# A change to a kernel

A Trainium2 kernel in raw Bass. Each change is traced through the code before it is run; then its result is given, and at the end why.

## The inputs

From the reference program:

~~~python
kernel_name = 'mk_adj_preln_d4_adj_128_d39bb3'
~~~

The reference program's inputs, by name, type and shape:

~~~text
x: float32 [8192, 128]
adj: float32 [8192, 8192]
L0_gnn_t: float32 [1]
L0_gnn_alpha: float32 [1]
L0_gnn_W: float32 [128, 128]
L0_gnn_b: float32 [128]
L1_gnn_W: float32 [128, 128]
L2_gnn_W: float32 [128, 128]
L2_gnn_b: float32 [128]
L3_gnn_W: float32 [128, 128]
L3_gnn_b: float32 [128]
~~~

## The kernel

This version passes the check below. Parts that the changes do not touch are left out, as marked.

~~~python
import concourse.bass as bass
from concourse import mybir
from contextlib import ExitStack
P = 128
TPG = 4
GROUP = TPG * P
PIECE = 512
SLOTS = 4
TOPK = 32
PREFIX = 64
NEAR = 4
ROUNDS_ALL = TOPK // 8
# ... lines 13 to 17 left out
NAT = 4
CT = 4
SGG = 2
LN_EPS = 1e-5
# ... lines 22 to 29 left out
AX = mybir.AxisListType
# ... lines 31 to 33 left out
class Steps:
    def __init__(self, engine, semaphore, carrier):
        self.engine, self.semaphore, self.carrier = engine, semaphore, carrier
# ... lines 37 to 39 left out
    def mark(self, instruction):
        instruction.then_inc(self.semaphore, 1)
        self.k += 1
        return self.k
    def settle(self, k=None, tell=None):
        self.engine.wait_ge(self.semaphore, self.value(self.k if k is None else k))
        if tell is not None:
            self.engine.sem_inc(tell, 1)
        elif self.turn is not None:
            self.engine.sem_inc(self.carrier, 1)
    def link(self, instruction, tell=None):
        self.mark(instruction)
        self.settle(tell=tell)
# ... lines 53 to 57 left out
def build(nc, x, adj, alpha, w0, b0, w1, w2, b2, w3, b3, out):
    N = x.shape[0]
    NT = N // P
    NG = NT // TPG
# ... lines 62 to 73 left out
    PREPS = [(0, 3), (3, 6), (6, 9), (9, 12), (12, 16)]
# ... lines 75 to 77 left out
    NKEY = 3
    KROWS = 2
# ... lines 80 to 82 left out
    x_v = x.rearrange("(t p) f -> p t f", p=P)
# ... lines 84 to 93 left out
    with ctx:
# ... lines 95 to 98 left out
        def sem(name):
            return ctx.enter_context(nc.semaphore(name))
        X = sb("X", [P, NT, P])
        HB = sb("HB", [P, NT, ROW])
        H = HB[:, :, 0:P]
        GR = sb("GR", [P, NT, ROW])
        G = GR[:, :, 0:P]
        AGG = H
        D = sb("D", [P, 9 * 1024])
        PIECES = sb("PIECES", [P, max(SLOTS * TPG * PIECE, N)])
        ATS = sb("ATS", [P, NAT, 2 * GROUP])
        AT = [ATS[:, i, :] for i in range(NAT)]
        HT = sb("HT", [P, 2, GROUP])
        agg4 = sb("agg4", [P, TPG, P])
        wnat = agg4[:, 0:2, :]
# ... lines 114 to 116 left out
        ident = sb("ident", [P, P])
        W = [sb(f"W{i}", [P, P]) for i in range(4)]
        bias = sb("bias", [P, 3, P])
        alph = sb("alph", [P, 2])
# ... lines 121 to 140 left out
        sm = sb("sm", [P, 14, NT])
# ... lines 142 to 149 left out
        nothing = sb("nothing", [P, FAR_OWN])
# ... lines 151 to 163 left out
        SQ = D[:, 0:N].rearrange("p (t f) -> p t f", f=P)
# ... lines 165 to 180 left out
        KEPT = 2 * GROUP // P
        far_kept = HT[:, :, :].rearrange("p b x -> p (b x)").rearrange("p (k f) -> p k f", f=P)
        gmax, pmax = agg4[:, 0, :], agg4[:, 1, :]
        part_max = [gmax, pmax, W[0][:, :]]
# ... lines 185 to 204 left out
        KEY = [part(TPG * PIECE).rearrange("p (r x) -> p r x", r=TPG) for _ in range(NKEY)]
        psT = [pb(f"psT{i}", [P, 2 * GROUP]) for i in range(2)]
        psU = pb("psU", [P, 2 * GROUP])
        psA, psN = psU[:, 0:GROUP], psU[:, GROUP:2 * GROUP]
        psX = pb("psX", [P, GROUP])
        psY = pb("psY", [P, GROUP])
        halves = [psN, psA]
        scratch = [0]
        def narrow(n):
            scratch[0] += n
            assert scratch[0] <= psY.shape[1]
            return psY[:, scratch[0] - n:scratch[0]]
# ... lines 217 to 226 left out
        banks = [[psT[i][:, 0:GROUP], psT[i][:, GROUP:2 * GROUP], (psA, psN)[i]] for i in range(2)]
# ... lines 228 to 232 left out
        def opens(r):
            return any(r == first for first, _ in SPANS)
        def closes(r):
# ... lines 236 to 245 stand in the diff
        act_step = sem("act_step")
        piece_loaded = [sem(f"piece_loaded{i}") for i in range(SLOTS)]
        pass_ready = sem("pass_ready")
# ... lines 249 to 260 left out
        ctl_ready = sem("ctl_ready")
        row_loaded = sem("row_loaded")
        row_used = sem("row_used")
# ... lines 264 to 274 stand in the diff
        squared = sem("squared")
        sums_squared = sem("sums_squared")
        h2_ready = sem("h2_ready")
# ... lines 278 to 295 left out
        extra_constants = sem("extra_constants")
# ... lines 297 to 304 left out
        own_added = sem("own_added")
        out_scaled = sem("out_scaled")
        out_taken = sem("out_taken")
# ... lines 308 to 314 stand in the diff
        def pause(count):
            for _ in range(count):
                yield
        FULL_N = 16 * (OWN_N + NEAR_POOL)
        PIECES_L1 = NSG * NP
        def prep_rows(first, end):
            return sm[:, :, 0:(end - first) * TPG] if end == NG else smp[:, :, 0:(end - first) * TPG]
        def tiles_of(A, g):
            return A[:, bass.ds(g * TPG, TPG)]
        def loaded(q):
# ... lines 325 to 338 stand in the diff
                with sp.If(any_general > 0):
                    with sp.Fori(0, NT) as t:
                        general = sp.value_load(CTL[0:1, 2, bass.ds(t, 1)], min_val=0, max_val=1)
                        sp.wait_ge(row_used, t + 1)
                        sp.sem_inc(carrier["sp"], 1)
# ... lines 344 to 347 left out
            def store_pairs(n):
                for K in (2 * n, 2 * n + 1):
                    sp.wait_ge(pair_copied, K + 1)
                    sp.dma_start(turned[K // NP, K % NP, :, :], AT[K % NAT]).then_inc(pair_stored[K % NAT], 16)
# ... lines 352 to 378 left out
            for k in range(2):
                sp.wait_ge(x_done, k + 1)
                sp.dma_start(out_v[:, HALF[k], :], X[:, HALF[k], :]).then_inc(s_out, 16)
            sp.wait_ge(s_out, 32)
        @block.gpsimd
        def _(pool):
            pool.memset(ident[:, :], 0.0).then_inc(s_ident, 1)
            pool.wait_ge(s_ident, 1)
            pool.affine_select(out=ident[:, :], in_=ident[:, :], compare_op=ALU.not_equal, fill=1.0,
# ... lines 388 to 393 left out
                      allow_small_or_imprecise_dtypes=True).then_inc(ident_ready, 1)
            pool.memset(nothing[:, :], float(PREFIX)).then_inc(extra_constants, 1)
            pool.memset(IDXG[:, :, :], PREFIX).then_inc(extra_constants, 1)
# ... lines 397 to 402 stand in the diff
            pool.iota(row_base, [[STRIDE, TPG]], base=-PREFIX, channel_multiplier=0,
                      allow_small_or_imprecise_dtypes=True).then_inc(pick_constants, 1)
            pool.iota(cbase, [[PIECE, NPC], [STRIDE, TPG]], base=0, channel_multiplier=0,
# ... lines 406 to 416 left out
            def gather(slot, rows, index, done, inc):
                pool.indirect_dma_start(slot, None, rows, bass.IndirectOffsetOnAxis(ap=index, axis=0)).then_inc(done, inc)
            def own_gathers(ring, rows, index, done):
                for k in range(ring.shape[1]):
                    gather(ring[:, k, :], rows, index[:, k:k + 1], done, 16)
            def pool_gathers(ring, rows, index, n, cuts, done):
                def leaf(count):
                    most = ring.shape[1]
                    for k in range(count):
                        share = most * (k + 1) // count - most * k // count
                        gather(ring[:, k, :], rows, index[:, k:k + 1], done, 16 * share)
# ... lines 428 to 432 left out
                with pool.Else():
                    pool_gathers(ring, rows, index, n, cuts[1:], done)
# ... lines 435 to 438 left out
            with pool.Fori(0, NG // 2) as i:
                for par in range(2):
                    n = pool.value_load(CTL[0:1, 0, bass.ds(i * 2 + par, 1)], min_val=1, max_val=NEAR_POOL)
                    pool.wait_ge(idx_staged, i * 2 + (par + 1))
                    pool.sem_inc(carrier["pool"], 1)
# ... lines 444 to 448 left out
            with pool.If(any_general > 0):
                with pool.Fori(0, NT) as t:
                    pool.wait_ge(extra_staged, t + 1)
                    pool.sem_inc(carrier["pool"], 1)
                    for k in range(TOPK):
                        gather(extra[:, k, :], table, idx_extra[:, k:k + 1], extra_gathered[k % 2], 16)
                    for i in range(2):
                        pool.wait_ge(extra_gathered[i], t * (8 * TOPK) + 8 * TOPK)
                        pool.sem_inc(carrier["pool"], 1)
                pool.wait_ge(extra_reduced, NT)
            with pool.Fori(0, NG // 2) as i:
                for par in range(2):
                    n = pool.value_load(CTL[0:1, 1, bass.ds(i * 2 + par, 1)], min_val=1, max_val=FAR_POOL)
                    pool.wait_ge(idx_staged, i * 2 + (NG + par + 1))
                    pool.sem_inc(carrier["pool"], 1)
                    own_gathers(far_own[par], table, idx_own[par], far_own_gathered[par])
                    pool.wait_ge(far_pool_free, i * 2 + (par + 1))
                    pool.sem_inc(carrier["pool"], 1)
                    pool_gathers(far_pools[par], table, idx_pool[par], n, FAR_CUTS, far_pool_gathered[par])
        @block.tensor
        def _(pe):
            pe.wait_ge(s_load, LOADS)
# ... lines 471 to 492 stand in the diff
                    pe.wait_ge(piece_loaded[n % SLOTS], 16 * (n // SLOTS + 1))
                if K >= 2:
                    pe.wait_ge(pair_copied, K - 1)
                for b in range(2):
                    x0 = h * 2 * P + b * P
                    for r in range(TPG):
                        last = nc.tensor.transpose(psT[h][:, b * GROUP + r * P:b * GROUP + (r + 1) * P],
                                                   pieces[n % SLOTS][:, r, x0:x0 + P], ident[:, :])
                last.then_inc(pair_transposed, 1)
            def add_pair(K):
# ... lines 503 to 506 left out
                for b in range(2):
                    j = 2 * k + b
                    for r in range(TPG):
                        last = nc.tensor.matmul(sum4(r), AT[K % NAT][:, b * GROUP + r * P:b * GROUP + (r + 1) * P],
                                                HB[:, j, :], start=(j == 0 and r % 2 == 0),
                                                stop=(j == NT - 1 and r % 2 == 1))
                last.then_inc(pair_used, 1)
            def turn_h1(u, b):
# ... lines 515 to 519 left out
                for r in range(TPG):
                    last = nc.tensor.transpose(psX[:, r * P:(r + 1) * P], G[:, u * TPG + r, :], ident[:, :])
                last.then_inc(pj_turned, 1)
            def project_h1(u, b):
                pe.wait_ge(pj_copied, u + 1)
                if u:
                    pe.wait_ge(pj_taken, u)
                for r in range(TPG):
                    last = nc.tensor.matmul((psX if b < len(PREPS) - 1 else psY)[:, r * P:(r + 1) * P], HT[:, u % 2, r * P:(r + 1) * P], W[1][:, :],
# ... lines 529 to 536 stand in the diff
                    add_pair(K)
                    for b, (first, end) in enumerate(PREPS[:-1]):
                        turned_from = end * NP + 20 + 2 * (end - first)
# ... lines 540 to 544 left out
            def turn_h2(u):
                pe.wait_ge(h2_ready, u + 1)
                pe.wait_ge(pj_copied, UNITS + u)
                for r in range(TPG):
                    last = nc.tensor.transpose(psX[:, r * P:(r + 1) * P], AGG[:, u * TPG + r, :], ident[:, :])
                last.then_inc(pj_turned, 1)
            def project_h2(u):
# ... lines 552 to 555 left out
                for r in range(TPG):
                    last = nc.tensor.matmul(psY[:, r * P:(r + 1) * P], HT[:, u % 2, r * P:(r + 1) * P], W[2][:, :],
                                            start=True, stop=True)
                last.then_inc(pj_out, 1)
            def turn_prefix():
                pe.wait_ge(pj_taken, UNITS + 1)
                pe.wait_ge(pj_copied, UNITS + SGG)
                nc.tensor.transpose(psX[:, 0:PREFIX], AGG[0:PREFIX, 0, :], ident[0:PREFIX, 0:PREFIX])\
                    .then_inc(prefix_t, 1)
            def turn_prefix_back():
                pe.wait_ge(pj_taken, UNITS + SGG)
                pe.wait_ge(prefix_scanned, 1)
                nc.tensor.transpose(psY[0:PREFIX, P:2 * P], pfx[:, 1, :], ident[:, :]).then_inc(prefix_n, 1)
            def turned_pass():
                pe.wait_ge(pair_copied, PAIRS)
                pe.wait_ge(agg_copied, NG)
                for s in range(NSG):
                    for k in range(NP):
# ... lines 574 to 577 left out
                        if s == 0:
                            for b, (first, _) in enumerate(PREPS):
                                if 2 * k == first * TPG:
                                    pe.wait_ge(g_ready, b + 1)
                        for b in range(2):
                            j = 2 * k + b
                            for r in range(TSG):
                                last = nc.tensor.matmul(acc(s % 2, r), block_of(q % SLOTS, b, r),
                                                        GR[:, j, :], start=(j == 0 and opens(r)),
                                                        stop=(j == NT - 1 and closes(r)))
                        last.then_inc(piece_multiplied, 1)
# ... lines 589 to 609 left out
            def chunk_products():
                with pe.Fori(0, CHUNKS // 2) as i:
                    for par in range(2):
                        pe.wait_ge(tiles_made, i * (2 * CT) + (par + 1) * CT)
                        pe.sem_inc(carrier["pe"], 1)
                        with pe.Fori(0, NSG // 2) as j:
                            for h in range(2):
                                pe.wait_ge(sums_added, i * (2 * NSG) + j * 2 + (par * NSG + h + 1))
                                for kk in range(2):
# ... lines 619 to 621 left out
                                    for b in range(2):
                                        jj = 2 * kk + b
                                        for r in range(TSG):
                                            last = nc.tensor.matmul(acc(h, r), block_of(slot, b, r),
                                                                    Hc[par][:, jj, :], start=(jj == 0 and opens(r)),
                                                                    stop=(jj == CT - 1 and closes(r)))
                                    last.then_inc(piece_multiplied, 1)
            def project_out():
                for u in range(NG):
                    pe.wait_ge(out_scaled, u // (NG // 2) + 1)
                    pe.wait_ge(pj_copied, 2 * UNITS + u)
                    for r in range(TPG):
                        last = nc.tensor.transpose(psT[u % 2][:, r * P:(r + 1) * P], AGG[:, u * TPG + r, :],
                                                   ident[:, :])
                    last.then_inc(pj_turned, 1)
                    pe.wait_ge(pj_copied, 2 * UNITS + u + 1)
                    if u >= 2:
                        pe.wait_ge(out_taken, u - 1)
                    for r in range(TPG):
                        last = nc.tensor.matmul(halves[u % 2][:, r * P:(r + 1) * P],
# ... lines 642 to 651 stand in the diff
            project_out()
        @block.scalar
        def _(act):
            st = Steps(act, act_step, carrier["act"])
            asked = [0]
            def wait_job():
                asked[0] += 1
                act.wait_ge(for_act, asked[0])
# ... lines 660 to 673 stand in the diff
                    act.wait_ge(pair_used, K - NAT + 1)
                    act.wait_ge(pair_stored[K % NAT], 16 * (K // NAT))
                nc.scalar.activation(AT[K % NAT], psT[K % 2][:, :], ACT.Copy).then_inc(pair_copied, 1)
            def mask(K):
                n, rows = K // 2, slice(K % 2 * KROWS, (K % 2 + 1) * KROWS)
# ... lines 679 to 681 left out
                nc.scalar.activation(KEY[n % NKEY][:, rows, :], pieces[n % SLOTS][:, rows, :], ACT.Sign)\
                    .then_inc(masked, 1)
            def copy_sums(g):
# ... lines 685 to 687 left out
                for h in range(2):
                    t = g * TPG + 2 * h
                    nc.scalar.activation(RS[:, t:t + 2], sum4_rows(h)[:, :, P], ACT.Copy)
                    last = nc.scalar.activation(agg4[:, 2 * h:2 * h + 2, :], sum4_rows(h)[:, :, 0:P], ACT.Copy,
                                                scale=alph[:, 0:1])
                last.then_inc(agg_copied, 1)
            def prepare(first, end):
                tiles = range(first * TPG, end * TPG)
                ts = slice(first * TPG, end * TPG)
                def square(row, t):
                    st.mark(nc.scalar.activation(junk_tile, G[:, t, :], ACT.Square, accum_out=sm[:, row, t:t + 1]))
                    st.settle()
# ... lines 700 to 705 left out
                st.settle()
                nc.scalar.activation(sm[:, 1, ts], sm[:, 0, ts], ACT.Sqrt, scale=1.0 / P, bias=eps_col[:, :])\
                    .then_inc(from_act, 1)
                yield from pause(9)
                wait_job()
                for t in tiles:
                    square(2, t)
                    if t % TPG == TPG - 1:
# ... lines 714 to 717 left out
                        nc.scalar.activation(HT[:, u % 2, :], psX[:, :], ACT.Copy).then_inc(pj_copied, 1)
# ... lines 719 to 721 left out
                st.settle(tell=from_act)
# ... lines 723 to 728 left out
                st.settle()
                nc.scalar.activation(sm[:, 7:9, ts], sm[:, 2:4, ts], ACT.Sqrt).then_inc(from_act, 1)
                yield from pause(7)
                job(sm[:, 13, ts], sm[:, 12, ts], ACT.Ln)
# ... lines 733 to 757 left out
            def take_sums(s):
# ... lines 759 to 764 left out
                for n, (first, end) in enumerate(SPANS):
                    ts = slice(s * TSG + first, s * TSG + end)
                    nc.scalar.activation(DEN[:, ts], acc_rows(s % 2, n)[:, :, P], ACT.Copy)
                    last = nc.scalar.activation(AGG[:, ts, :], acc_rows(s % 2, n)[:, :, 0:P], ACT.Copy)
                last.then_inc(sg_copied, 1)
            def l1_rows(s):
# ... lines 771 to 777 left out
                job(sm[:, 6, ts], sm[:, 6, ts], ACT.Tanh)
                job(sm[:, 13, ts], sm[:, 12, ts], ACT.Ln)
                wait_job()
                for t in tiles:
                    st.mark(nc.scalar.activation(AGG[:, t, :], AGG[:, t, :], ACT.Relu, scale=sm[:, 8, t:t + 1]))
                st.settle()
                squares_of(AGG, 2, tiles)
                st.settle(tell=from_act)
                job(sm[:, 2, ts], sm[:, 2, ts], ACT.Sqrt)
                job(sm[:, 3, ts], sm[:, 2, ts], ACT.Tanh)
                wait_job()
                squares_of(AGG, 1, tiles)
                st.settle()
                nc.scalar.activation(sm[:, 1, ts], sm[:, 1, ts], ACT.Sqrt, scale=1.0 / P, bias=eps_col[:, :])\
                    .then_inc(from_act, 1)
                wait_job()
                for u in range(2 * first, 2 * end):
                    for t in range(u * TPG, (u + 1) * TPG):
                        st.mark(nc.scalar.activation(AGG[:, t, :], AGG[:, t, :], ACT.Relu, scale=sm[:, 1, t:t + 1]))
                    st.settle(tell=h2_ready)
                act.sem_inc(from_act, 1)
                for u in range(2 * first, 2 * end):
                    act.wait_ge(pj_turned, UNITS + u + 1)
                    act.wait_ge(pj_out, UNITS + u - 1)
                    nc.scalar.activation(HT[:, u % 2, :], psX[:, :], ACT.Copy).then_inc(pj_copied, 1)
                act.wait_ge(pj_taken, UNITS + 2 * end)
                nc.scalar.dma_start(table_v[:, ts, :], AGG[:, ts, :]).then_inc(table_stored[s], 16)
                if first == 0:
                    act.wait_ge(prefix_t, 1)
                    nc.scalar.activation(pfx[:, 0, :], psX[:, 0:PREFIX], ACT.Copy).then_inc(prefix_copied, 1)
                    act.wait_ge(prefix_n, 1)
                    nc.scalar.activation(pfxn[0:PREFIX, :], psY[0:PREFIX, P:2 * P], ACT.Copy).then_inc(prefix_ready, 1)
                    act.wait_ge(prefix_ready, 1)
                    act.wait_ge(extra_constants, 4)
                    nc.scalar.dma_start(table[0:HEAD, :], pfxn[:, :]).then_inc(head_stored, 16)
            def l3_tile(t):
# ... lines 814 to 816 left out
                st.mark(nc.scalar.activation(junk_tile, X[:, t, :], ACT.Copy, accum_out=col[0]))
                st.settle()
                st.mark(nc.scalar.activation(col[1], col[0], ACT.Copy, scale=-1.0 / P))
                st.settle()
                st.mark(nc.scalar.activation(xc[:, par, :], X[:, t, :], ACT.Identity, bias=col[1]))
                st.settle()
                st.mark(nc.scalar.activation(junk_tile, xc[:, par, :], ACT.Square, accum_out=col[2]))
                st.settle()
                nc.scalar.activation(col[3], col[2], ACT.Sqrt, scale=RSP[:, t:t + 1], bias=EPSR[:, t:t + 1])\
# ... lines 826 to 829 left out
                st.mark(nc.scalar.activation(Hc[c % 2][:, t % CT, P:ROW], DINV[:, t:t + 1], ACT.Copy))
                st.settle()
                act.wait_ge(scaled, t + 1)
                nc.scalar.activation(Hc[c % 2][:, t % CT, 0:P], xc[:, par, :], ACT.Relu, scale=col[4])\
                    .then_inc(tiles_made, 1)
                act.wait_ge(tiles_made, t + 1)
# ... lines 836 to 854 stand in the diff
                take_sums(s)
                l1_rows(s)
            for t in range(NT):
                l3_tile(t)
            act.sem_inc(squared, 1)
# ... lines 860 to 863 left out
            act.sem_inc(sums_squared, 1)
            job(sm[:, 2, :], sm[:, 2, :], ACT.Sqrt)
            job(sm[:, 13, :], sm[:, 12, :], ACT.Ln)
            job(sm[:, 4, :], sm[:, 4, :], ACT.Tanh, scale=0.5)
            job(sm[:, 13, :], sm[:, 12, :], ACT.Ln)
            def clip_rows(u):
                act.wait_ge(out_taken, u + 1)
                tiles = range(u * TPG, (u + 1) * TPG)
                st.mark(nc.scalar.activation(AGG[:, u * TPG:(u + 1) * TPG, :], AGG[:, u * TPG:(u + 1) * TPG, :],
                                             ACT.Relu))
                st.settle()
                squares_of(AGG, 2, tiles)
            for u in range(NG):
                act.wait_ge(pj_turned, 2 * UNITS + u + 1)
                act.wait_ge(pj_out, 2 * UNITS + u - 1)
                nc.scalar.activation(HT[:, u % 2, :], psT[u % 2][:, 0:GROUP], ACT.Copy).then_inc(pj_copied, 1)
                if u >= 2:
                    clip_rows(u - 2)
            clip_rows(NG - 2)
            clip_rows(NG - 1)
            act.sem_inc(sums_squared, 1)
            job(sm[:, 2, :], sm[:, 2, :], ACT.Sqrt)
            job(sm[:, 3, :], sm[:, 2, :], ACT.Tanh)
        @block.vector
        def _(dve):
            v = nc.vector
            st = Steps(dve, dve_step, carrier["dve"])
            link, mark, settle = st.link, st.mark, st.settle
            asked = [0]
            def S(k, ts=slice(0, NT)):
                return sm[:, k, ts]
            def tell_act(n=1):
                asked[0] += n
                dve.sem_inc(for_act, n)
            def answered():
                dve.wait_ge(from_act, asked[0])
            def ask():
                tell_act()
                answered()
            def by_row(a, n=NT):
                return a.unsqueeze(2).to_broadcast([P, n, P])
            def by_feature(n):
# ... lines 906 to 927 stand in the diff
                link(v.reciprocal(q, q))
                link(v.scalar_tensor_tensor(a, y, 1.0, q, ALU.add, ALU.mult))
                tell_act()
            def artanh_ends(out, y, ts=slice(0, NT)):
# ... lines 932 to 939 left out
                link(v.scalar_tensor_tensor(q, S(13, ts), -0.5, q, ALU.mult, ALU.add))
                link(v.tensor_tensor(q, q, m, ALU.mult))
                link(v.scalar_tensor_tensor(out, S(13, ts), 0.5, q, ALU.mult, ALU.add))
# ... lines 943 to 968 stand in the diff
                found = cand[g % 2]
                sp = small_of(g)
                cf, pf, kf = [a.rearrange("p c r e -> p (c r e)") for a in (found, pos, keys)]
                base = basep if g < NG - 1 else cbase
                near, far = slice(0, NEAR), slice(NEAR, NPC)
# ... lines 974 to 976 left out
                ts = slice(g * TPG, (g + 1) * TPG)
# ... lines 978 to 984 left out
                pk.mark(v.tensor_scalar(own4[:, :], ownp if g < NG - 1 else own4[:, :],
                                        float(g * GROUP) if g < NG - 1 else float(GROUP), None, ALU.add))
# ... lines 987 to 989 left out
                pk.mark(v.tensor_reduce(sp[:, 0, :], found[:, :, :, 7].rearrange("p c r -> p r c"), AX.X, ALU.max))
# ... lines 991 to 993 left out
                pk.mark(v.tensor_reduce(sp[:, 1, :], pos.rearrange("p c r e -> p r c e"), AX.XY, ALU.add))
# ... lines 995 to 1084 left out
            def prepare(first, end):
                ts = slice(first * TPG, end * TPG)
                n = (end - first) * TPG
                rows = prep_rows(first, end)
# ... lines 1089 to 1105 left out
                ps = psY if end == NG else psX
# ... lines 1107 to 1154 left out
            def adjacency_pass():
                picks, sums, prep = iter(()), iter(()), iter(())
                for n in range(NPIECES):
# ... lines 1158 to 1173 left out
                    for h in range(2):
                        dve.wait_ge(keyed, n * TPG + (h + 1) * KROWS)
                        for r in range(h * KROWS, (h + 1) * KROWS):
                            last = v.max(cand[g % 2][:, c, r, :], KEY[n % NKEY][:, r, :])
                        last.then_inc(scanned, 1)
# ... lines 1179 to 1194 left out
            def general_form():
                STEPS = 3 * ROUNDS_ALL + 7
                any_general = dve.value_load(CTL[0:1, 3, 0:1], min_val=0, max_val=1)
                with dve.If(any_general > 0):
                    ge = Steps(dve, general_step, carrier["dve"])
                    with dve.Fori(0, NG) as g:
                        ge.enter(g, STEPS * TPG)
                        for r in range(TPG):
# ... lines 1203 to 1205 left out
                            dve.sem_inc(carrier["dve"], 1)
# ... lines 1207 to 1222 left out
                            with dve.Else():
                                dve.sem_inc(general_step, STEPS)
                                dve.sem_inc(row_used, 1)
# ... lines 1226 to 1269 left out
            def near_group(g):
# ... lines 1271 to 1276 left out
                dve.sem_inc(carrier["dve"], 1)
# ... lines 1278 to 1295 left out
            def merge_extra():
                any_general = dve.value_load(CTL[0:1, 3, 0:1], min_val=0, max_val=1)
                with dve.If(any_general > 0):
                    with dve.Fori(0, NT) as t:
                        v.tensor_copy(idx_extra[:, :].unsqueeze(1), IDXG[:, bass.ds(t, 1), :]).then_inc(extra_staged, 1)
                        for i in range(2):
                            dve.wait_ge(extra_gathered[i], t * (8 * TOPK) + 8 * TOPK)
                            dve.sem_inc(carrier["dve"], 1)
# ... lines 1304 to 1306 left out
                        dve.sem_inc(carrier["dve"], 1)
# ... lines 1308 to 1310 left out
                        dve.sem_inc(extra_reduced, 1)
            def far_own_rows(t, count):
                g, par = t // TPG, t // TPG % 2
                if t % TPG == 0:
                    dve.wait_ge(far_own_gathered[par], 16 * OWN_F * (g // 2 + 1))
                    dve.sem_inc(carrier["dve"], 1)
# ... lines 1317 to 1324 left out
            def far_pool_max(t, n, cuts):
                par, r = t // TPG % 2, t % TPG
                kept_before, reduced_before = NT + t * (TURNS // 2), NT + t * TURNS
                def leaf(count):
# ... lines 1329 to 1348 left out
                    if turns < TURNS // 2:
                        dve.sem_inc(pool_kept, TURNS // 2 - turns)
                        dve.sem_inc(pool_reduced, reduced_before + TURNS - step)
# ... lines 1352 to 1358 left out
            def far_tile(t):
# ... lines 1360 to 1366 left out
                dve.sem_inc(carrier["dve"], 1)
                far_pool_max(t, n, FAR_CUTS)
                dve.wait_ge(pool_reduced, NT + (t + 1) * TURNS)
                dve.sem_inc(carrier["dve"], 1)
                v.tensor_tensor(X[:, t, :], X[:, t, :], gmax, ALU.add).then_inc(x_ready, 1)
                if r == TPG - 1:
                    dve.sem_inc(far_pool_free, 1)
            def invert_root(t):
                par = t % 2
                dve.wait_ge(rooted, t + 1)
                v.reciprocal(tsc[:, par, 4:5], tsc[:, par, 3:4]).then_inc(scaled, 1)
            def l1_rows(s):
# ... lines 1379 to 1439 left out
                link(v.reciprocal(T(2), T(2)))
                link(v.tensor_tensor(T(3), T(3), T(2), ALU.mult))
                link(v.tensor_tensor(AGG[:, ts, :], AGG[:, ts, :], by_row(T(3), n), ALU.mult))
                link(v.tensor_tensor(X[:, ts, :], X[:, ts, :], AGG[:, ts, :], ALU.add))
                yield
                link(v.tensor_reduce(T(0), X[:, ts, :], AX.X, ALU.add))
                link(v.tensor_scalar(T(0), T(0), -1.0 / P, None, ALU.mult))
                link(v.tensor_tensor(AGG[:, ts, :], X[:, ts, :], by_row(T(0), n), ALU.add))
                tell_act()
                yield
                answered()
                link(v.reciprocal(T(1), T(1)))
                tell_act()
                yield
                for u in range(2 * first, 2 * end):
                    dve.wait_ge(pj_out, UNITS + u + 1)
                    v.tensor_tensor(AGG[:, u * TPG:(u + 1) * TPG, :], psY[:, :].rearrange("p (r f) -> p r f", f=P),
# ... lines 1457 to 1462 left out
            def turned_pass():
                near_done, merged_to = 0, 0
                for s in range(NSG):
                    for at, _ in enumerate(l1_rows(s), 1):
# ... lines 1467 to 1472 left out
                    if s == NSG - 1:
                        dve.sem_inc(far_pool_free, 1)
# ... lines 1475 to 1477 left out
                dve.sem_inc(far_pool_free, 1)
            def add_sums(c, s):
# ... lines 1480 to 1483 left out
                for n, (first, end) in enumerate(SPANS):
                    sums = GR[:, s * TSG + first:s * TSG + end, :]
                    if c == 0:
                        last = v.tensor_copy(sums, acc_rows(m % 2, n))
                    else:
                        last = v.tensor_tensor(sums, acc_rows(m % 2, n), sums, ALU.add)
                last.then_inc(sums_added, 1)
# ... lines 1491 to 1494 left out
                    .then_inc(own_added, 1)
                dve.wait_ge(own_added, c + 1)
            pk = Steps(dve, pick_step, carrier["dve"])
# ... lines 1498 to 1510 stand in the diff
            adjacency_pass()
            dve.sem_inc(flags_ready, 1)
            dve.wait_ge(flags_reduced, 1)
            link(v.tensor_scalar(ctlf[:, 2, :], FLAGR[0:1, 2, :], 0.0, None, ALU.is_gt))
            for k, most in enumerate((NEAR_POOL, FAR_POOL)):
# ... lines 1516 to 1518 left out
            link(v.tensor_reduce(CTL[:, 3, 0:1], ctlf[:, 2, :], AX.X, ALU.max), tell=ctl_ready)
# ... lines 1520 to 1524 left out
            link(v.tensor_scalar(EPSR[:, :], S(3), LN_EPS, None, ALU.mult))
            ask()
            link(v.reciprocal(DINV[:, :], S(3)))
# ... lines 1528 to 1549 left out
            link(v.reciprocal(S(2), S(2)))
# ... lines 1551 to 1553 left out
            link(v.reciprocal(S(5), S(5)))
# ... lines 1555 to 1558 left out
            ask()
            link(v.tensor_scalar(S(3), S(2), 1e-7, 1.0 - 1e-7, ALU.max, ALU.min))
            artanh(S(4), S(3))
            ask()
            link(v.reciprocal(S(6), S(3)))
# ... lines 1564 to 1603 left out
~~~

## The check

Each version is built for the chip and then run in the instruction-level simulator with its race detector on. The run must end, and the outputs must be finite and agree with the reference within bounds. A version can fail by a data race, a semaphore race, a deadlock, NaN or inf, wrong values, a read of memory that it has not written, or a refusal by the build. The simulator fills memory that was never written with NaN and refuses most reads of bytes that still belong to an earlier tile.

## Change 1, to the kernel above

~~~diff
--- before.py
+++ after.py
@@ -236,10 +236,19 @@
             return any(r == end - 1 for _, end in SPANS)
         s_load = sem("s_load")
         s_ident = sem("s_ident")
+        x_loaded = [sem(f"x_loaded{c}") for c in range(4)]
+        x_centred = sem("x_centred")
+        x_squared = sem("x_squared")
+        h0_ready = sem("h0_ready")
+        h0_turned = sem("h0_turned")
+        h0_copied = sem("h0_copied")
+        h0_out = sem("h0_out")
+        h0_taken = sem("h0_taken")
         ident_ready = sem("ident_ready")
         pick_constants = sem("pick_constants")
         prefix_copied = sem("prefix_copied")
         weights_transposed = sem("weights_transposed")
+        weights_copied = sem("weights_copied")
         carrier = {e: sem(f"carrier_{e}") for e in ("dve", "act", "pe", "sp", "pool")}
         dve_step = sem("dve_step")
         pick_step = sem("pick_step")
@@ -264,11 +273,6 @@
         general_step = sem("general_step")
         for_act = sem("for_act")
         from_act = sem("from_act")
-        staged = sem("staged")
-        stage_read = sem("stage_read")
-        hT_copied = sem("hT_copied")
-        projected = sem("projected")
-        proj_out = sem("proj_out")
         pair_stored = [sem(f"pair_stored{i}") for i in range(NAT)]
         piece_multiplied = sem("piece_multiplied")
         sg_copied = sem("sg_copied")
@@ -308,7 +312,10 @@
         x_done = sem("x_done")
         s_out = sem("s_out")
         block = ctx.enter_context(nc.Block())
-        LOADS = 9 * 16
+        LOADS = 8 * 16
+        QUARTERS = 4
+        QUARTER = [slice(c * NT // QUARTERS, (c + 1) * NT // QUARTERS) for c in range(QUARTERS)]
+        PER_QUARTER = NG // QUARTERS
         HALF = [slice(0, NT // 2), slice(NT // 2, NT)]
         UNITS = NG
         STORED = 16 * (PAIRS // NAT)
@@ -325,14 +332,8 @@
             return 16 * (NG * K4 + q // SLOTS + 1)
         @block.sync
         def _(sp):
-            sp.dma_start(X[:, :, :], x_v).then_inc(s_load, 16)
-            sp.dma_start(wnat[:, 0, :], w0).then_inc(s_load, 16)
-            sp.dma_start(wnat[:, 1, :], w2).then_inc(s_load, 16)
-            sp.dma_start(W[1][:, :], w1).then_inc(s_load, 16)
-            sp.dma_start(W[3][:, :], w3).then_inc(s_load, 16)
-            for n, b in enumerate((b0, b2, b3)):
-                sp.dma_start(bias[:, n, :], b.partition_broadcast(P)).then_inc(s_load, 16)
-            sp.dma_start(alph[:, 0:1], alpha.partition_broadcast(P)).then_inc(s_load, 16)
+            for c, rows in enumerate(QUARTER):
+                sp.dma_start(X[:, rows, :], x_v[:, rows, :]).then_inc(x_loaded[c], 16)
             def general_rows():
                 sp.wait_ge(ctl_ready, 1)
                 any_general = sp.value_load(CTL[0:1, 3, 0:1], min_val=0, max_val=1)
@@ -397,6 +398,7 @@
             pool.memset(no_key[:, :], 0.0).then_inc(extra_constants, 1)
             pool.wait_ge(extra_constants, 3)
             pool.memset(pfxn[PREFIX:HEAD, :], FAR_BELOW).then_inc(extra_constants, 1)
+            pool.wait_ge(extra_constants, 4)
             pool.wait_ge(pass_ready, 1)
             pool.memset(ones, 1.0).then_inc(pick_constants, 1)
             pool.memset(taken, -7.0).then_inc(pick_constants, 1)
@@ -471,22 +473,32 @@
             pe.wait_ge(ident_ready, 4)
             nc.tensor.transpose(psX[:, 0:P], wnat[:, 0, :], ident[:, :])
             nc.tensor.transpose(psX[:, P:2 * P], wnat[:, 1, :], ident[:, :]).then_inc(weights_transposed, 1)
-            def project(n, w):
-                with pe.Fori(0, NG // 2) as i:
-                    for h in range(2):
-                        pe.wait_ge(staged, i * 2 + (n * NG + h + 1))
-                        for r in range(TPG):
-                            last = nc.tensor.transpose(psT[h][:, r * P:(r + 1) * P],
-                                                       AT[h][:, r * P:(r + 1) * P], ident[:, :])
-                        last.then_inc(stage_read, 1)
-                    for h, ps in enumerate((psX, psY)):
-                        pe.wait_ge(hT_copied, i * 2 + (n * NG + h + 1))
-                        pe.wait_ge(proj_out, i * 2 + (n * NG + h + 1))
-                        for r in range(TPG):
-                            last = nc.tensor.matmul(ps[:, r * P:(r + 1) * P],
-                                                    AT[h][:, GROUP + r * P:GROUP + (r + 1) * P], W[w][:, :],
-                                                    start=True, stop=True)
-                        last.then_inc(projected, 1)
+            def turn_h0(u):
+                if u % PER_QUARTER == 0:
+                    pe.wait_ge(h0_ready, u // PER_QUARTER + 1)
+                if u >= 2:
+                    pe.wait_ge(h0_copied, u - 1)
+                for r in range(TPG):
+                    last = nc.tensor.transpose(psT[u % 2][:, r * P:(r + 1) * P], H[:, u * TPG + r, :], ident[:, :])
+                last.then_inc(h0_turned, 1)
+            def project_h0(u):
+                pe.wait_ge(h0_copied, u + 1)
+                if u >= 2:
+                    pe.wait_ge(h0_taken, u - 1)
+                for r in range(TPG):
+                    last = nc.tensor.matmul((psX, psY)[u % 2][:, r * P:(r + 1) * P], HT[:, u % 2, r * P:(r + 1) * P],
+                                            W[0][:, :], start=True, stop=True)
+                last.then_inc(h0_out, 1)
+            def first_rows():
+                for c in range(QUARTERS):
+                    first = c * PER_QUARTER
+                    turn_h0(first)
+                    for u in range(first, first + PER_QUARTER):
+                        if u + 1 < first + PER_QUARTER:
+                            turn_h0(u + 1)
+                        if u == 0:
+                            pe.wait_ge(weights_copied, 2)
+                        project_h0(u)
             def turn_pair(K):
                 n, h = K // 2, K % 2
                 if h == 0:
@@ -529,8 +541,9 @@
                                             start=True, stop=True)
                 last.then_inc(pj_out, 1)
             def adjacency_pass():
+                pe.wait_ge(h0_copied, NG)
                 turn_pair(0)
-                pe.wait_ge(pass_ready, 1)
+                pe.wait_ge(h0_taken, NG)
                 for K in range(PAIRS):
                     if K + 1 < PAIRS:
                         turn_pair(K + 1)
@@ -642,10 +655,8 @@
                                                 HT[:, u % 2, r * P:(r + 1) * P], W[3][:, :], start=True, stop=True)
                     last.then_inc(pj_out, 1)
             pe.sem_inc(piece_multiplied, SLOTS)
-            pe.sem_inc(stage_read, 2)
             pe.sem_inc(sums_added, 2)
-            pe.sem_inc(projected, 2)
-            project(0, 0)
+            first_rows()
             adjacency_pass()
             turned_pass()
             chunk_products()
@@ -660,14 +671,28 @@
             def job(out, in_, func, **kw):
                 wait_job()
                 nc.scalar.activation(out, in_, func, **kw).then_inc(from_act, 1)
-            def project(n):
-                with act.Fori(0, NG // 2) as i:
-                    for h in range(2):
-                        act.wait_ge(stage_read, i * 2 + (n * NG + h + 1 + 2))
-                        act.wait_ge(projected, i * 2 + (n * NG + h + 1))
-                        act.sem_inc(carrier["act"], 1)
-                        nc.scalar.activation(AT[h][:, GROUP:2 * GROUP], psT[h][:, 0:GROUP], ACT.Copy)\
-                            .then_inc(hT_copied, 1)
+            def copy_h0(u):
+                act.wait_ge(h0_turned, u + 1)
+                if u >= 2:
+                    act.wait_ge(h0_out, u - 1)
+                nc.scalar.activation(HT[:, u % 2, :], psT[u % 2][:, 0:GROUP], ACT.Copy).then_inc(h0_copied, 1)
+            def take_h0(u):
+                act.wait_ge(h0_out, u + 1)
+                nc.scalar.activation(H[:, u * TPG:(u + 1) * TPG, :],
+                                     (psX, psY)[u % 2][:, :].rearrange("p (r f) -> p r f", f=P), ACT.Copy)\
+                    .then_inc(h0_taken, 1)
+            def first_rows(c):
+                first = c * PER_QUARTER
+                copy_h0(first)
+                for u in range(first, first + PER_QUARTER):
+                    if u + 1 < first + PER_QUARTER:
+                        copy_h0(u + 1)
+                    take_h0(u)
+            def square_rows(c):
+                act.wait_ge(x_centred, c + 1)
+                nc.scalar.activation(SQ[:, QUARTER[c], :], H[:, QUARTER[c], :], ACT.Square).then_inc(x_squared, 1)
+            def root_rows(c):
+                job(sm[:, 1, QUARTER[c]], sm[:, 0, QUARTER[c]], ACT.Sqrt)
             def copy_pair(K):
                 act.wait_ge(pair_transposed, K + 1)
                 if K >= NAT:
@@ -836,19 +861,29 @@
                 st.mark(nc.scalar.activation(junk_tile, Hc[c % 2][:, t % CT, 0:P], ACT.Square,
                                              accum_out=R2[:, t:t + 1]))
                 st.settle()
-            def squares(A):
-                for k in range(2):
-                    job(SQ[:, HALF[k], :], A[:, HALF[k], :], ACT.Square)
-            def layernorm():
-                squares(H)
-                job(sm[:, 1, :], sm[:, 0, :], ACT.Sqrt)
-            act.sem_inc(proj_out, 2)
+            act.dma_start(wnat[:, 0, :], w0).then_inc(s_load, 16)
+            act.dma_start(wnat[:, 1, :], w2).then_inc(s_load, 16)
+            act.dma_start(W[1][:, :], w1).then_inc(s_load, 16)
+            act.dma_start(W[3][:, :], w3).then_inc(s_load, 16)
+            for n, b in enumerate((b0, b2, b3)):
+                act.dma_start(bias[:, n, :], b.partition_broadcast(P)).then_inc(s_load, 16)
+            act.dma_start(alph[:, 0:1], alpha.partition_broadcast(P)).then_inc(s_load, 16)
+            square_rows(0)
+            square_rows(1)
             act.wait_ge(weights_transposed, 1)
-            st.mark(nc.scalar.activation(W[0][:, :], psX[:, 0:P], ACT.Copy))
-            st.mark(nc.scalar.activation(W[2][:, :], psX[:, P:2 * P], ACT.Copy))
-            st.settle()
-            layernorm()
-            project(0)
+            nc.scalar.activation(W[0][:, :], psX[:, 0:P], ACT.Copy).then_inc(weights_copied, 1)
+            nc.scalar.activation(W[2][:, :], psX[:, P:2 * P], ACT.Copy).then_inc(weights_copied, 1)
+            root_rows(0)
+            square_rows(2)
+            first_rows(0)
+            root_rows(1)
+            square_rows(3)
+            first_rows(1)
+            root_rows(2)
+            first_rows(2)
+            root_rows(3)
+            first_rows(3)
+            act.wait_ge(h0_taken, NG)
             adjacency_pass()
             job(sm[:, 3, :], sm[:, 3, :], ACT.Sqrt)
             for s in range(NSG):
@@ -906,22 +941,26 @@
                 return bias[:, n, :].unsqueeze(1).to_broadcast([P, NT, P])
             def group_bias(n):
                 return bias[:, n, :].unsqueeze(1).to_broadcast([P, TPG, P])
-            def layernorm():
-                link(v.tensor_reduce(S(0), X[:, :, :], AX.X, ALU.add))
-                link(v.tensor_scalar(S(0), S(0), -1.0 / P, None, ALU.mult))
-                link(v.tensor_tensor(H[:, :, :], X[:, :, :], by_row(S(0)), ALU.add))
-                squares(0)
-                link(v.tensor_scalar(S(0), S(0), 1.0 / P, LN_EPS, ALU.mult, ALU.add))
-                ask()
-                link(v.reciprocal(S(1), S(1)))
-                link(v.scalar_tensor_tensor(H[:, :, :], H[:, :, :], 0.0, by_row(S(1)), ALU.max, ALU.mult))
-            def squares(k):
-                first = asked[0]
-                tell_act(2)
-                for n, half in enumerate(HALF):
-                    dve.wait_ge(from_act, first + n + 1)
-                    mark(v.tensor_reduce(sm[:, k, half], SQ[:, half, :], AX.X, ALU.add))
-                settle()
+            def centre_rows(c):
+                rows = QUARTER[c]
+                dve.wait_ge(x_loaded[c], 16)
+                link(v.tensor_reduce(S(0, rows), X[:, rows, :], AX.X, ALU.add))
+                link(v.tensor_scalar(S(0, rows), S(0, rows), -1.0 / P, None, ALU.mult))
+                v.tensor_tensor(H[:, rows, :], X[:, rows, :], by_row(S(0, rows), NT // QUARTERS), ALU.add)\
+                    .then_inc(x_centred, 1)
+            def spread_rows(c):
+                rows = QUARTER[c]
+                dve.wait_ge(x_squared, c + 1)
+                link(v.tensor_reduce(S(0, rows), SQ[:, rows, :], AX.X, ALU.add))
+                link(v.tensor_scalar(S(0, rows), S(0, rows), 1.0 / P, LN_EPS, ALU.mult, ALU.add))
+                tell_act()
+            def clip_rows(c):
+                rows = QUARTER[c]
+                dve.wait_ge(from_act, c + 1)
+                dve.wait_ge(x_centred, c + 1)
+                link(v.reciprocal(S(1, rows), S(1, rows)))
+                v.scalar_tensor_tensor(H[:, rows, :], H[:, rows, :], 0.0, by_row(S(1, rows), NT // QUARTERS),
+                                       ALU.max, ALU.mult).then_inc(h0_ready, 1)
             def artanh_asks(y, ts=slice(0, NT)):
                 a, q = S(12, ts), S(11, ts)
                 link(v.tensor_scalar(q, y, -1.0, 1.0, ALU.mult, ALU.add))
@@ -943,26 +982,6 @@
             def artanh(out, y):
                 artanh_asks(y)
                 artanh_ends(out, y)
-            def project(n, src, dest):
-                def stage(i, h):
-                    dve.wait_ge(stage_read, i * 2 + (n * NG + h + 1))
-                    dve.sem_inc(carrier["dve"], 1)
-                    v.tensor_copy(AT[h][:, 0:GROUP], tiles_of(src, i * 2 + h)).then_inc(staged, 1)
-                def take(i, h, g):
-                    dve.wait_ge(projected, i * 2 + (n * NG + h + 1 + 2))
-                    dve.sem_inc(carrier["dve"], 1)
-                    ps = (psX, psY)[h][:, :].rearrange("p (r f) -> p r f", f=P)
-                    v.tensor_copy(g, ps).then_inc(proj_out, 1)
-                for h in range(2):
-                    stage(0, h)
-                with dve.Fori(0, NG // 2 - 1) as i:
-                    for h in range(2):
-                        stage(i + 1, h)
-                    for h in range(2):
-                        take(i, h, tiles_of(dest, i * 2 + h))
-                for h in range(2):
-                    take(NG // 2 - 1, h, dest[:, (NG - 2 + h) * TPG:(NG - 1 + h) * TPG, :])
-                dve.wait_ge(proj_out, (n + 1) * NG + 2)
             def small_of(g):
                 return s4p if g < NG - 1 else s4
             def pick(g):
@@ -1498,13 +1517,24 @@
             dve.sem_inc(row_used, 1)
             link(v.memset(eps_col[:, :], LN_EPS))
             link(v.memset(HB[:, :, P], 1.0))
+            centre_rows(0)
+            centre_rows(1)
+            spread_rows(0)
+            centre_rows(2)
+            clip_rows(0)
+            spread_rows(1)
+            centre_rows(3)
+            clip_rows(1)
+            spread_rows(2)
+            clip_rows(2)
+            spread_rows(3)
+            clip_rows(3)
+            dve.sem_inc(pass_ready, 1)
+            dve.wait_ge(h0_taken, NG)
             dve.wait_ge(s_load, LOADS)
             dve.wait_ge(ident_ready, 4)
             dve.wait_ge(extra_constants, 4)
             link(v.tensor_scalar(alph[:, 1:2], alph[:, 0:1], -1.0, 1.0, ALU.mult, ALU.add))
-            layernorm()
-            project(0, H, H)
-            dve.sem_inc(pass_ready, 1)
             dve.wait_ge(pick_constants, 4)
             link(v.tensor_copy(basep, cbase))
             link(v.tensor_copy(ownp, own4[:, :]))
~~~

### Trace

1. Hunks in order.
 - Semaphores: twelve are added (`x_loaded[0..3]`, `x_centred`, `x_squared`, five `h0_*`, `weights_copied`), and five staging ones go.
 - Constants: `LOADS` goes from 144 to 128. `QUARTER` has four slices, and `PER_QUARTER` = 16/4 = 4.
 - SP: X is loaded in quarters. The eight small loads move to ACT.
 - Pool: `wait_ge(extra_constants, 4)` is added.
 - PE: `project` becomes `turn_h0`/`project_h0`, using H, psT bank 0 of each pair, HT, psX/psY and W[0]. The `adjacency_pass` waits change.
 - ACT: `copy_h0`, `take_h0`, `square_rows` and `root_rows` are new. The weight copies count on `weights_copied`.
 - DVE: the layernorm is quartered, staging is removed, and `pass_ready` moves earlier.

2. Loads. Does any wait miss a count? ACT issues w0, w2, w1, w3, three biases and alpha, which is 8 × 16 = 128 = `LOADS`. PE waits for the full total before reading `wnat`. DVE waits for it before reading `alph`. ACT reads `alph` only in `copy_sums`, after `act.wait_ge(weights_transposed, 1)`, whose increment follows PE's load wait. Each X quarter has a private semaphore and is read after `dve.wait_ge(x_loaded[c], 16)`. The Trainium skill asks for the full 16 and warns about DMAs sharing one semaphore. Here only the complete total is used on `s_load`, so no partial fill can satisfy it.

3. Shapes. PREPS ends at 16, so NG = 16, NT = 64 and N = 8192. A quarter is 16 tiles. `by_row(..., 16)` gives [P,16,128], matching H and X. SQ takes 8192 of D's 9216 columns. Each `h0` transpose or matmul group writes 512 fp32, one bank.

4. DVE layernorm for quarter 0.
 - The sum and its scaling are linked. The subtraction increments `x_centred`.
 - ACT squares after `act.wait_ge(x_centred, c + 1)`.
 - `spread_rows` overwrites S(0, rows). Could the subtraction still be reading it? `dve.wait_ge(x_squared, c + 1)` follows ACT's square, which followed `x_centred`, so that read has ended.
 - `clip_rows` writes H in place. The square's read is finished by the same chain, and S(1) arrives through `from_act`.
 - Column P of HB is memset and linked beforehand.

5. Job counting. DVE calls `tell_act()` four times, so `asked[0]` = 4. ACT's `root_rows` calls `wait_job` four times, so its count is also 4. The old totals were 3 and 3. Later code counts through `asked`, so both sides shift equally. `from_act >= c + 1` matches values 1 to 4, as nothing earlier touches `from_act`.

6. Deadlock between DVE and ACT.
 - DVE order: c0, c1, s0, c2, clip0, s1, c3, clip1, s2, clip2, s3, clip3.
 - ACT order: sq0, sq1, weights, root0, sq2, rows0, root1, sq3, rows1, root2, rows2, root3, rows3.
 - clip0 needs root0, which needs s0, which needs sq0. sq2 needs c3rd centring, and c2 precedes clip0. rows0 needs h0_ready 1, from clip0.
 - root1 needs s1, and sq1 is long done. sq3 needs c3, issued before clip1. clip1 needs root1.
 - s2 needs sq2. root2 needs s2 and follows rows1, which needs clip1. The last quarter repeats this. No cycle appears.
 - The weight wait on ACT depends on PE, whose only needs are `s_load` and `ident_ready`. Pool's new wait comes after its own fourth memset, and the other three increments are also Pool's.

7. PE against ACT, first trips.
 - PE: turn0, turn1, proj0, turn2, proj1, turn3, proj2, proj3, turn4.
 - ACT: copy0, copy1, take0, copy2, take1, copy3, take2, take3, copy4.
 - turn2 waits copied 1. proj0 waits copied 1 and weights_copied 2. copy2 waits turned 3 and out 1. proj2 waits copied 3 and taken 1, and take0 needs out 1.
 - Middle, u = 4: turn4 waits h0_ready 2 and copied 3. copy4 waits out 3. proj4 waits copied 5 and taken 3.
 - Last, u = 15: proj15 waits copied 16 and taken 14. take15 waits out 16. Every needed action is earlier on the peer's list.

8. Buffer reuse. Does psT[u%2] get rewritten while it is read? `h0_copied >= u-1` means copy u-2 is complete. HT[u%2]: `h0_out >= u-1` means project u-2 has read it. psX/psY: `h0_taken >= u-1` covers take u-2. H of group u is rewritten after `h0_out >= u+1`, which follows its transpose through `h0_copied`. proj0 overwrites the weight transposes in psX, but `pe.wait_ge(weights_copied, 2)` closes both reads and orders W[0]. Simultaneous accesses therefore fall in different banks.

9. Entry to the adjacency pass. The old `pass_ready` wait on PE is gone. What did it cover? `turn_pair(0)` writes psT after `h0_copied >= 16`. The sums reuse other banks and read HB after `h0_taken >= 16`. Column P is ordered through `h0_ready`. Piece loads have their own semaphores. ACT, which later writes KEY in D, has passed root3, signalled after the last SQ reduction settled.

10. The earlier `pass_ready`. Pool may now write its constants while quarter 3 is being projected. If they lie in D, SQ's last read is settled in `spread_rows(3)`, before `clip_rows(3)` and the increment. The projection touches H, HT, psT, psX, psY and W[0], none in D. The exact placement of `ones`, `taken` and the iota targets is left out. DVE's own copies wait for `h0_taken`.

11. Removed waits and names. AT staging goes entirely, with its `stage_read`, `projected` and `proj_out` credits, so AT is first written by `copy_pair`. The printed remainder uses none of the removed functions or semaphores. Lines 860-863 and 1564-1603 are unseen. Net semaphore growth is seven against the 256 on the core, of which some are reserved; the full total cannot be formed.

12. Legality. The DMAs issued from ACT are plain, same-dtype loads, which the Trainium skill's DMA page allows on that queue. ACT reads PSUM and writes SBUF. GpSimd touches no PSUM. The arithmetic is still max(H,0) times the reciprocal root, so values are unchanged.

13. Weighing. No fault was found. The riskiest access is Pool's earlier write of its constants over D, closed by the linked reduction in `spread_rows(3)` preceding `dve.sem_inc(pass_ready, 1)`. Next is proj0 into psX, closed by `weights_copied`. The forecast is a pass, with the residue in omitted aliases.

Verdict before the run: it passes the check (chance of passing: 83 in 100).

### Result

The version passed the check.

## Why change 1 passed

A near version failed with a data race:

~~~text
PsumBankConflict: PSUM bank conflict (core 0): PE WRITE(psY) and the earlier DVE WRITE(psY) both use PSUM bank 7, partitions 0-31, and nothing orders them: the earlier instruction is DVE instruction #35 and engine PE is only synchronized with DVE instructions through #30.
Prior Instruction I-27173 : DVE TensorReduce out=[dt.float32@psY_set+24:[[512, 128], [1, 4]]] in=[dt.float32@PIECES_set:[[8192, 128], [512, 4], [1, 64]]] op=AluOpType.min axis=AxisListType.X  update:S[pick_step]++1
[cut]
~~~

From that version to this one:

~~~diff
--- before.py
+++ after.py
@@ -1531,4 +1531,5 @@
             clip_rows(3)
             dve.sem_inc(pass_ready, 1)
+            dve.wait_ge(h0_taken, NG)
             dve.wait_ge(s_load, LOADS)
             dve.wait_ge(ident_ready, 4)
~~~

The easiest break is in bank `psY`. `project_h0` puts every odd unit there through `(psX, psY)[u % 2]`, and DVE's pick scratch sits there too: `narrow` returns slices of `psY`. In the old kernel DVE took the projections itself, after `projected`, and ended on `dve.wait_ge(proj_out, (n + 1) * NG + 2)`, so its scratch writes came later.

Now ACT does the taking, and DVE finishes with `clip_rows(3)` while PE may still be projecting. `dve.wait_ge(h0_taken, NG)` restores the order: the sixteenth `h0_taken` follows `take_h0(15)`, which waited for `h0_out` 16, so all PE writes and ACT reads of `psY` are over.

The near version lacks only that line. Its message names a PE write and DVE's `TensorReduce` into `psY`, updating `pick_step`, in bank 7. PE was synchronized with DVE only through #30, and the write was #35. The PE write is likely one of `project_h0`, since the message does not name its function. The deciding rule is in the message: two engines on one bank and the same partitions need an order. The Trainium skill's PSUM page says the same per bank and quadrant, with a `PSUM_COLLISION` error on hardware. No chip run is shown.

The trace in hindsight. The forecast was right, but the place that mattered was not examined. Step 10 touches the line that decided it in passing: "DVE's own copies wait for `h0_taken`". Step 8 checks `psX`/`psY` between PE and ACT only, and no step mentions that `narrow` places DVE scratch in `psY`. Step 13 names Pool's constants over D and the weight copies as the riskiest accesses instead. The pass settles for the simulator the aliases left open in steps 10 and 11, and the space for seven more semaphores. Step 10 rested on left-out placements of `ones`, `taken` and the iota targets.

To carry over. When evacuation of a PSUM bank moves from one engine to another, list the former engine's other uses of that bank, scratch slices included, and find the wait that now orders them after the last matmul and the last read.
